# A change to a kernel

A Trainium2 kernel in raw Bass. Each change is traced through the code before it is run; then its result is given, and at the end why.

## The inputs

The reference program's inputs, by name, type and shape:

~~~text
x: float32 [4096, 128]
adj: float32 [4096, 4096]
L0_gnn_context: float32 [4096, 256]
L0_gnn_W_common: float32 [128, 256]
L0_gnn_w_left: float32 [128]
L0_gnn_b_left: float32 []
L0_gnn_w_right: float32 [128]
L0_gnn_b_right: float32 []
L0_ffn_Wr: float32 [128, 8]
L0_ffn_br: float32 [8]
L0_ffn_ln_g: float32 [8, 128]
L0_ffn_ln_b: float32 [8, 128]
L0_ffn_W1: float32 [8, 128, 512]
L0_ffn_b1: float32 [8, 512]
L0_ffn_W2: float32 [8, 512, 128]
L0_ffn_b2: float32 [8, 128]
~~~

## The kernel

This version passes the check below. Parts that the changes do not touch are left out, as marked.

~~~python
import concourse.bass as bass
from concourse import mybir
from contextlib import ExitStack
FP32 = mybir.dt.float32
FP32R = mybir.dt.float32r
U32 = mybir.dt.uint32
ALU = mybir.AluOpType
BF16 = mybir.dt.bfloat16
I32 = mybir.dt.int32
ACT = mybir.ActivationFunctionType
AX_X = mybir.AxisListType.X
P = 128
N = 4096
D = 128
T = N // P
KC = 256 // P
IT = 4
G = T // IT
GI = IT * P
JC = 512
C = N // JC
JB = JC // P
RING = 4
NB = N // P
E = 8
H = 512
HB = H // P
DA = D + 1
# ... lines 29 to 35 stand in the diff
POST_OWN = 26
ACT_OWN = 2
POOL_OWN = 19
# ... lines 39 to 45 stand in the diff
    def __init__(self, engine, sem):
        self.engine, self.sem, self.base, self.n = engine, sem, 0, 0
    def __call__(self, instruction):
        instruction.then_inc(self.sem, 1)
        self.n += 1
        self.wait()
    def mark(self, instruction):
        instruction.then_inc(self.sem, 1)
        self.n += 1
    def wait(self):
        self.engine.wait_ge(self.sem, self.base + self.n)
# ... lines 57 to 59 left out
    def leave(self, steps):
        assert self.n == self.per_step, (self.n, self.per_step)
        self.base, self.n = self.outside + steps * self.per_step, 0
def build(nc, x, adj, context, W_common, w_left, b_left, w_right, b_right,
          Wr, br, ln_g, ln_b, W1, b1, W2, b2, out):
    ctx = ExitStack()
    with ctx:
        def sb(name, shape, dt=FP32):
            return ctx.enter_context(nc.sbuf_tensor(name, shape, dt))
        def sem(name):
            return ctx.enter_context(nc.semaphore(name))
        routed_rows = nc.dram_tensor("routed_rows", (PADS + SPARE * TR, PW), FP32, kind="Internal").ap()
        results = nc.dram_tensor("results", (2 * N + (E + SPARE) * TR, D), FP32, kind="Internal").ap()
        ring = sb("adj_ring", [P, RING, IT, JC])
        mring = sb("mask_ring", [P, RING, IT, JC], BF16)
        xt = sb("x_rows", [P, T, D])
        xh_all = sb("x_norm_aug", [P, T, DA + 1])
        xh = xh_all[:, :, 0:DA]
        beta_row = sb("beta_row", [P, GI])
        wide = sb("wide", [P, 2 * E * H])
        ctx_sb = wide[:, :].rearrange("p (t k) -> p t k", t=T)
# ... lines 81 to 83 left out
        b2_row = sb("b2_row", [P, E * D])
# ... lines 85 to 91 left out
        before = sb("before", [P, P], BF16)
# ... lines 93 to 98 left out
        blr = sb("b_left_right", [P, 2])
        ctxT = sb("context_T", [P, 2, IT * P])
        lr = sb("left_right", [P, 2, T])
        rmax = sb("r_max", [P, 4])
        uv = sb("u_v_minus_u", [P, 3, T])
# ... lines 104 to 112 stand in the diff
        post_stats = sb("post_stats", [P, 2, IT, 6])
        pm = sb("post_mean_scratch", [P, 2, 8, IT])
        y1 = sb("y1", [P, IT, D])
        yT = sb("yT", [P, GI])
        lg = sb("logits", [P, IT, E])
# ... lines 118 to 131 left out
        hold = sb("hold", [P, 1])
        dest = sb("dest", [P, T, 2])
        pay = sb("payload", [P, IT, 2, PW])
        padt = sb("padding", [P, 2 * E, PW])
# ... lines 136 to 139 left out
        kk = sb("tile_numbers", [P, NT])
        cmp = sb("tile_past_expert", [P, 2, E, NT])
# ... lines 142 to 149 left out
        yb = sb("y_biased", [P, 2, 2, D])
        yo = sb("y_out", [P, 4, 2, D])
        w1e = sb("w1_of_tile", [P, 2, 2, H], FP32R)
        hT = sb("hidden_T", [P, 2, HB, TR])
        flat = ring[:].rearrange("p a b c -> p (a b c)")
        w1_hi = flat[:, 0:E * H]
        res = flat.rearrange("p (k t d) -> p k t d", k=2, t=T)
        ps = ctx.enter_context(nc.psum_tensor("psum", [P, 8, 512], FP32))
        SUMS, TURN, Y_T, BETA = 0, 2, 6, 7
        psH, psX, psY = 0, 4, 6
        ld_small, ld_x, ld_w = sem("ld_small"), [sem(f"ld_x{k}") for k in range(T // XT)], sem("ld_w")
        ld_ctx = [sem(f"ld_ctx{k}") for k in range(T // CT)]
        ld_bias = sem("ld_bias")
        adj_ld = [sem(f"adj_loaded{k}") for k in range(RING)]
        consts, rows_sb, dots = sem("consts_ready"), sem("folded_rows_sb"), sem("dots")
        dve_own, act_own, pool_own, pool_held = sem("dve_own"), sem("act_own"), sem("pool_own"), sem("pool_held")
        folded, folded_sb = sem("folded"), sem("folded_sb")
        ctxT_ps, ctxT_sb, ctxT_used = sem("ctxT_ps"), sem("ctxT_sb"), sem("ctxT_used")
        rowmax, allmax, u_ready, beta_in, beta_ok = (sem(n) for n in ("rowmax", "allmax", "u_ready", "beta_in", "beta_ok"))
        diag_ready, brow_ps = sem("diag_ready"), sem("brow_ps")
        var_ready, rstd_ready = sem("var_ready"), sem("rstd_ready")
        tested, turned, t_ready, masked, p_free = (sem(n) for n in ("adj_tested", "adj_turned", "t_ready", "masked", "p_free"))
        sums_free, first_sums = sem("sums_free"), sem("first_sums_done")
        y_ready, yT_ps, yT_sb, lg_ps, lg_in, lg_exp = (sem(n) for n in ("y_ready", "yT_ps", "yT_sb", "lg_ps", "lg_in", "lg_exp"))
        rden_ok, relu_ok, x_new, stats_ok, norm_ok = (sem(n) for n in ("rden_ok", "relu_ok", "x_new", "stats_ok", "norm_ok"))
        xn_ready, pay_ready, either_ok, rank_ps, slot_ok, scattered = (sem(n) for n in ("xn_ready", "pay_ready", "either_ok", "rank_ps", "slot_ok", "scattered"))
        lnb_ps, bias_ready, table_ok, pads_out = sem("lnb_ps"), sem("bias_ready"), sem("table_ok"), sem("pads_out")
        xs_ld = [sem(f"rows_loaded{k}") for k in range(4)]
        x_turned, xT_sb = sem("x_turned"), sem("xT_sb")
# ... lines 179 to 184 stand in the diff
        res_ld, summed, stored = [sem(f"results_loaded{k}") for k in range(4)], sem("summed"), sem("stored")
        adj_v = adj.rearrange("(g i p) (c j) -> g c p i j", p=P, i=IT, j=JC)
        out_v = out.rearrange("(t p) d -> p t d", p=P)
        context_v = context.rearrange("(t p) k -> p t k", p=P)
        x_v = x.rearrange("(t p) d -> p t d", p=P)
# ... lines 190 to 204 stand in the diff
        @block.sync
        def _(sp):
            def load(g, c):
                sp.dma_start(ring[:, c % RING], adj_v[g, c]).then_inc(adj_ld[c % RING], 16)
            sp.dma_start(wlr[:, 0:1], w_left.rearrange("(h o) -> h o", o=1)).then_inc(ld_small, 16)
            sp.dma_start(wlr[:, 1:2], w_right.rearrange("(h o) -> h o", o=1)).then_inc(ld_small, 16)
            sp.dma_start(wc_sb[:], W_common).then_inc(ld_small, 16)
            for col, b in ((0, b_left), (1, b_right)):
                sp.dma_start(blr[:, col:col + 1], b.rearrange("(a o) -> a o", a=1).broadcast_to([P, 1])).then_inc(ld_small, 16)
            def context_in(k):
                at = slice(CT * k, CT * (k + 1))
                sp.dma_start(ctx_sb[:, at], context_v[:, at]).then_inc(ld_ctx[k], 16)
            def x_in(k):
                at = slice(XT * k, XT * (k + 1))
                sp.dma_start(xt[:, at], x_v[:, at]).then_inc(ld_x[k], 16)
# ... lines 220 to 225 left out
            x_in(1)
            load(0, 1)
            x_in(2)
            load(0, 2)
# ... lines 230 to 236 stand in the diff
                    load(g + (1 if c >= C - RING else 0), (c + RING) % C)
            loads(0, False)
            sp.wait_ge(ctxT_ps, PAIRS)
            sp.wait_ge(dots, 1)
            sp.dma_start(w1.rearrange("p (e h) -> p e h", e=E), W1.rearrange("e d h -> d e h")).then_inc(ld_w, 16)
            sp.dma_start(w2.rearrange("p (e k d) -> p e k d", e=E, k=HB), W2.rearrange("e (k p) d -> p e k d", p=P)).then_inc(ld_w, 16)
            with sp.Fori(1, G - 1) as g:
                loads(g, False)
            loads(G - 1, True)
            sp.wait_ge(pads_known, 1)
            for e in range(E):
                at = sp.value_load(pad_at[0:1, e:e + 1], min_val=e * REGION, max_val=e * REGION + N)
                sp.dma_start(routed_rows[bass.ds(at, TR)].rearrange("(a p) w -> p a w", p=P), padt[:, 2 * e:2 * e + 2]).then_inc(pads_out, 16)
            sp.wait_ge(pads_out, 16 * E)
            sp.wait_ge(table_ok, 1)
            sp.wait_ge(scattered, 16 * 2 * T)
            def rows_in(h, q):
                if not (isinstance(h, int) and h == 0):
                    sp.wait_ge(row_info, 4 * h + (q - 3))
                at = sp.value_load(table[0:1, 1, bass.ds(4 * h + q, 1)], min_val=0, max_val=PADS + (SPARE - 1) * TR)
# ... lines 257 to 263 stand in the diff
                                 results[o * N + k * 8 * P:o * N + (k + 1) * 8 * P].rearrange("(t p) d -> p t d", p=P)).then_inc(res_ld[k], 16)
            for k in range(4):
                sp.wait_ge(summed, k + 1)
                sp.dma_start(out_v[:, 8 * k:8 * k + 8], res[:, 0, 8 * k:8 * k + 8]).then_inc(stored, 16)
            sp.wait_ge(stored, 16 * 4)
        @block.gpsimd
        def _(pool):
            own = Count(pool, pool_own)
            for c, (s, n) in enumerate(((masked, DEEP), (p_free, DEEP), (turned, DEEP * JB), (sums_free, 2))):
# ... lines 273 to 275 left out
            own.mark(nc.gpsimd.memset(onesb[:], 1.0))
            for t, value in ((quarter_d, D / 4.0), (inverse_d, 1.0 / D), (eps, EPS)):
                own.mark(nc.gpsimd.memset(t[:], value))
            own(nc.gpsimd.memset(padt[:], 0.0))
            for dst, src, op in ((ident, ones, ALU.is_equal), (identb, onesb, ALU.is_equal)):
                nc.gpsimd.affine_select(out=dst[:], in_=src[:], compare_op=op, fill=0.0, base=0,
                                        pattern=[[-1, P]], channel_multiplier=1).then_inc(consts, 1)
            nc.gpsimd.memset(half[:], -0.5).then_inc(consts, 1)
            nc.gpsimd.affine_select(out=before[:], in_=onesb[:], compare_op=ALU.is_gt, fill=0.0, base=0,
                                    pattern=[[1, P]], channel_multiplier=-1).then_inc(consts, 1)
            nc.gpsimd.memset(xh[:, :, D:DA], 1.0).then_inc(consts, 1)
            for t, pattern, base, mult in ((iota8[:], [[1, E]], 0, 0), (region0[:], [[REGION, E]], 0, 0), (carry[:], [[REGION, E]], 0, 0),
                                           (kk[:], [[1, NT]], 0, 0)):
                nc.gpsimd.iota(t, pattern=pattern, base=base, channel_multiplier=mult,
                               allow_small_or_imprecise_dtypes=True).then_inc(consts, 1)
            nc.gpsimd.iota(dest[:], pattern=[[P, T], [N, 2]], base=0, channel_multiplier=1,
# ... lines 292 to 303 stand in the diff
                nc.gpsimd.tensor_tensor(diag[:], ident[:].unsqueeze(1).broadcast_to([P, IT, P]),
                                        beta[:, bass.ds(IT * g, IT)].unsqueeze(2).broadcast_to([P, IT, P]), ALU.mult).then_inc(diag_ready, 1)
            pool.wait_ge(beta_ok, 1)
            diagonal(0)
            pool.dma_start(wr_sb[:], Wr).then_inc(ld_bias, 16)
            with nc.allow_non_contiguous_dma(reason="1024 elements each"):
                pool.dma_start(gcol[:], ln_g.rearrange("e d -> d e")).then_inc(ld_bias, 16)
                pool.dma_start(bcol[:], ln_b.rearrange("e d -> d e")).then_inc(ld_bias, 16)
            pool.dma_start(br_row[:], br.rearrange("(a e) -> a e", a=1).broadcast_to([P, E])).then_inc(ld_bias, 16)
            pool.dma_start(b2_row[:], b2.rearrange("(a e) d -> a (e d)", a=1).broadcast_to([P, E * D])).then_inc(ld_bias, 16)
# ... lines 314 to 320 stand in the diff
            nc.gpsimd.memset(held[:, 0:1], 0.0).then_inc(pool_held, 1)
# ... lines 322 to 343 stand in the diff
                                            in_=pay[:, i, k], in_offset=None).then_inc(scattered, 16)
            def add_to_x(g):
                pool.wait_ge(relu_ok, g + 1)
                nc.gpsimd.tensor_tensor(xt[:, bass.ds(IT * g, IT)], xt[:, bass.ds(IT * g, IT)], y1[:], ALU.add).then_inc(x_new, 1)
            def destinations(g):
                own(nc.gpsimd.tensor_copy(pay[:, :, :, D], dest[:, bass.ds(IT * g, IT)]))
                pool.wait_ge(xn_ready, g + 1)
                pool.wait_ge(slot_ok, g + 1)
# ... lines 352 to 363 stand in the diff
            def last_power(k):
                pool.wait_ge(last_var, k + 1)
                nc.gpsimd.tensor_tensor(pm[:, k, 6], pm[:, k, 3], half[:, 0:IT], ALU.pow).then_inc(norm_ok, 2)
            next_diagonal(0)
            pool.wait_ge(spares_out, 16)
            nc.gpsimd.iota(padt[:, :, D], pattern=[[P, 2 * E]], base=2 * N, channel_multiplier=1,
                           allow_small_or_imprecise_dtypes=True).then_inc(consts, 1)
            post(0, rows_before=False)
            with pool.Fori(1, G - 2) as g:
                own.enter(g - 1, POOL_OWN)
# ... lines 374 to 382 stand in the diff
            scatter(G - 2, 2)
            last_power(0)
            scatter(G - 2, 3)
            pool.wait_ge(scattered, 16 * 2 * IT * (G - 1))
            last_power(1)
            destinations(G - 1)
            for i in range(IT):
                scatter(G - 1, i)
            def send(h, q):
                pool.wait_ge(y_gated, 4 * h + (q + 1))
                carry_wait(4 * h + (q + G))
                for a in range(2):
                    pool.indirect_dma_start(out=results, out_offset=bass.IndirectOffsetOnAxis(ap=dq[:, q, a:a + 1], axis=0),
                                            in_=yo[:, q, a], in_offset=None).then_inc(sent[q], 16)
            steps(pool, send)
        @block.scalar
        def _(act):
# ... lines 400 to 402 left out
            for n in range(PAIRS):
# ... lines 404 to 408 left out
            nc.scalar.activation(uv[:, 0], lr[:, 1], ACT.Exp, bias=rmax[:, 2:3]).then_inc(u_ready, 1)
            nc.scalar.activation(uv[:, 1], lr[:, 1], ACT.Exp, bias=rmax[:, 3:4], scale=SLOPE).then_inc(u_ready, 1)
            act.wait_ge(beta_in, 1)
            nc.scalar.activation(beta[:], lR[:], ACT.Exp, scale=SLOPE - 1.0).then_inc(beta_ok, 1)
# ... lines 413 to 418 left out
            def post_relu(g):
                act.wait_ge(rden_ok, g + 1)
                for i in range(IT):
                    last = nc.scalar.activation(y1[:, i], gsum[:, i, 0:D], ACT.Relu, scale=rden[:, i:i + 1])
                last.then_inc(relu_ok, 1)
            def post_norm(g, last=False):
                if last:
                    act.wait_ge(last_bias, 1)
                else:
                    act.wait_ge(norm_ok, 4 * g + 2)
                for i in range(IT):
                    last = nc.scalar.activation(y1[:, i], xt[:, bass.ds(IT * g + i, 1)].rearrange("p a d -> p (a d)"), ACT.Identity,
                                                scale=pm[:, 0, 6, i:i + 1], bias=pm[:, 0, 7, i:i + 1])
# ... lines 432 to 435 left out
            def post_tokens(g, last=False):
                if last:
                    act.wait_ge(last_bias, 2)
                else:
                    act.wait_ge(norm_ok, 4 * g + 4)
                for i in range(IT):
                    last = nc.scalar.activation(pay[:, i, 0, 0:D], y1[:, i], ACT.Identity,
                                                scale=pm[:, 1, 6, i:i + 1], bias=pm[:, 1, 7, i:i + 1])
                own(last)
                nc.scalar.activation(pay[:, :, 1, 0:D], pay[:, :, 0, 0:D], ACT.Copy).then_inc(xn_ready, 1)
            def post_exp(g):
# ... lines 447 to 452 stand in the diff
                nc.scalar.activation(w1[:, at], w1[:, at], ACT.Copy, scale=gcol[:, e:e + 1]).then_inc(w1_scaled, 1)
            def high_w1(e):
                act.wait_ge(tested, (G - 1) * C + (C - RING + e * H // (IT * JC) + 1))
                act.wait_ge(w1_scaled, e + 1)
                at = slice(e * H, (e + 1) * H)
                nc.scalar.activation(w1_hi[:, at].bitcast(FP32R), w1[:, at], ACT.Copy).then_inc(w1_high, 1)
            def group(g, before_it, last=False):
                act.wait_ge(brow_ps, g + 1)
                if before_it:
                    act.wait_ge(t_ready, g * NB)
                own(nc.scalar.activation(beta_row[:], ps[:, BETA], ACT.Copy))
# ... lines 464 to 469 stand in the diff
                        high_w1(b - (NB - E))
                    act.wait_ge(masked, g * NB + (b + 1))
                    nc.scalar.activation(tbuf[:, b % DEEP], beta_row[:], ACT.Relu, bias=uv[:, 2, b:b + 1],
                                         scale=uv[:, 1, b:b + 1]).then_inc(t_ready, 1)
            group(0, False)
            with act.Fori(1, G - 1) as g:
                own.enter(g - 1, ACT_OWN)
                group(g, True)
                own.leave(G - 2)
            group(G - 1, True, last=True)
            save_sums(G - 1)
            post_relu(G - 1)
            post_norm(G - 1, last=True)
            post_T(G - 1)
            post_exp(G - 1)
            post_tokens(G - 1, last=True)
            def turn_out(h, q):
# ... lines 487 to 489 left out
                nc.scalar.activation(xT_hi[:, q % 2], ps[:, psX + q % 2, 0:TR], ACT.Copy).then_inc(xT_sb, 1)
            def gelu(h, q):
# ... lines 492 to 495 left out
                for j in range(HB):
                    last = nc.scalar.activation(hT[:, q % 2, j], ps[:, psH + 2 * (q % 2) + j // 2, (j % 2) * TR:(j % 2 + 1) * TR],
                                                ACT.Gelu, bias=b1c[:, bass.ds(e * HB + j, 1)])
# ... lines 499 to 509 left out
        def _(dve):
            own = Count(dve, dve_own)
            def centre(a, n):
                v = [stats[:, a:a + n, k] for k in range(6)]
                m = [ms[:, k, a:a + n] for k in range(6)]
                own.mark(nc.vector.tensor_tensor(m[0], v[1], v[4], ALU.add))
                own.mark(nc.vector.tensor_tensor(m[1], v[1], v[4], ALU.subtract))
                own(nc.vector.tensor_tensor(m[2], v[2], v[5], ALU.add))
                own.mark(nc.vector.tensor_scalar(m[3], m[0], 0.5, None, ALU.mult))
                own(nc.vector.tensor_tensor(m[5], m[1], m[1], ALU.mult))
                own(nc.vector.scalar_tensor_tensor(m[0], m[5], D / 4.0, m[2], ALU.mult, ALU.add))
# ... lines 521 to 548 stand in the diff
                own.mark(nc.vector.tensor_scalar(lr[:, o, 2 * PAIRS:T], lr[:, o, 2 * PAIRS:T], blr[:, o:o + 1], None, ALU.add))
                own.mark(nc.vector.tensor_scalar(lr[:, o, 0:2 * PAIRS],
                                                 ps[:, 0, 0:4 * PAIRS].rearrange("p (t o) -> p o t", o=2)[:, o],
                                                 blr[:, o:o + 1], None, ALU.add))
            own.wait()
            nc.vector.tensor_reduce(rmax[:, 0:1], lr[:, 1], AX_X, ALU.max).then_inc(rowmax, 1)
            dve.wait_ge(allmax, 1)
            own.mark(nc.vector.tensor_scalar(rmax[:, 2:3], rmax[:, 1:2], -1.0, None, ALU.mult))
            nc.vector.tensor_scalar(rmax[:, 3:4], rmax[:, 1:2], -SLOPE, None, ALU.mult).then_inc(allmax, 1)
# ... lines 558 to 574 stand in the diff
                dve.wait_ge(sums_free, 2 * g + 4)
                nc.vector.reciprocal(rden[:], gsum[:, :, D]).then_inc(rden_ok, 1)
            def post_stats_of(g, k, i):
                if i == 0:
                    dve.wait_ge(y_ready if k else x_new, g + 1)
                    nc.vector.memset(hold[:], 0.0)
                for n in (i, i + 1):
                    ins = nc.vector.bn_stats(post_stats[:, k, n], y1[:, n] if k else xt[:, IT * g + n])
                    own.mark(ins)
                if i == 2:
                    own.wait()
                    nc.vector.memset(hold[:], 0.0).then_inc(stats_ok, 1)
            def post_logits(g):
                dve.wait_ge(lg_ps, g + 1)
                own.mark(nc.vector.tensor_tensor(lg[:], ps[:, Y_T, 0:IT * E].rearrange("p (i e) -> p i e", i=IT),
                                                 br_row[:].unsqueeze(1).broadcast_to([P, IT, E]), ALU.add))
            def post_logits_max(g):
                own.wait()
                own(nc.vector.tensor_reduce(rtop[:], lg[:], AX_X, ALU.max))
                nc.vector.tensor_tensor(lgs[:], lg[:], rtop[:].unsqueeze(2).broadcast_to([P, IT, E]), ALU.subtract).then_inc(lg_in, 1)
            def post_top(g):
                dve.wait_ge(lg_exp, g + 1)
                nc.vector.memset(hold[:], 0.0)
                for i in range(IT):
                    own.mark(nc.vector.max(top[:, i], lg[:, i]))
            def post_which(g):
                own.wait()
                nc.vector.memset(hold[:], 0.0)
# ... lines 603 to 605 left out
            def post_chosen(g):
                dve.wait_ge(norm_ok, 4 * g + 3)
                own.wait()
# ... lines 609 to 611 left out
                nc.vector.tensor_tensor(either[:], chosen[:, :, 0], chosen[:, :, 1], ALU.add).then_inc(either_ok, 1)
# ... lines 613 to 620 left out
            def post_slots_out(g):
                own.wait()
                own(nc.vector.tensor_reduce(slotf[:], picked[:], AX_X, ALU.add))
                nc.vector.tensor_copy(slot[:], slotf[:]).then_inc(slot_ok, 1)
            def low_w1(e):
                at = slice(e * H, (e + 1) * H)
                dve.wait_ge(w1_high, e + 1)
                nc.vector.tensor_tensor(w1[:, at].bitcast(FP32R), w1[:, at], w1_hi[:, at], ALU.subtract).then_inc(w1_split, 1)
            def post_x(g):
                dve.wait_ge(relu_ok, g + 1)
                rows = slice(IT * g, IT * (g + 1))
                nc.vector.tensor_tensor(xt[:, rows], xt[:, rows], y1[:], ALU.add).then_inc(x_new, 1)
            def post_moments(g, k):
                post_stats_of(g, k, 0)
                post_stats_of(g, k, 2)
                v = [post_stats[:, k, :, n] for n in range(6)]
                m = [pm[:, k, n] for n in range(8)]
                own.mark(nc.vector.tensor_tensor(m[0], v[1], v[4], ALU.add))
                own.mark(nc.vector.tensor_tensor(m[1], v[1], v[4], ALU.subtract))
                own(nc.vector.tensor_tensor(m[2], v[2], v[5], ALU.add))
                own.mark(nc.vector.tensor_scalar(m[5], m[0], -0.5, None, ALU.mult))
                own(nc.vector.tensor_tensor(m[3], m[1], m[1], ALU.mult))
                own(nc.vector.scalar_tensor_tensor(m[4], m[3], D / 4.0, m[2], ALU.mult, ALU.add))
                nc.vector.tensor_scalar(m[3], m[4], 1.0 / D, EPS, ALU.mult, ALU.add).then_inc(last_var, 1)
                dve.wait_ge(norm_ok, 4 * g + (2 * k + 1))
                nc.vector.tensor_tensor(m[7], m[5], m[6], ALU.mult).then_inc(last_bias, 1)
            services = {3: post_sums,
                        8: lambda g: post_stats_of(g, 0, 0), 9: lambda g: post_stats_of(g, 0, 2),
# ... lines 649 to 664 stand in the diff
                    dve.wait_ge(t_ready, g * NB + (b + 1))
                    dve.wait_ge(p_free, g * NB + (b + 1))
                    nc.vector.scalar_tensor_tensor(pbuf[:, b % DEEP], tbuf[:, b % DEEP], uv[:, 0, b:b + 1],
                                                   ps[:, TURN + b % DEEP].bitcast(BF16)[:, 0:GI],
                                                   ALU.add, ALU.mult).then_inc(masked, 1)
            group(0, True, False)
            dve.wait_ge(ld_bias, 6 * 16)
            dve.wait_ge(consts, 10)
            with dve.Fori(1, G - 1) as g:
                own.enter(g - 1, POST_OWN)
                group(g, False, False)
                own.leave(G - 2)
            group(G - 1, False, True)
            post_sums(G - 1)
            dve.wait_ge(lnb_ps, E)
            nc.vector.tensor_tensor(b1c[:], b1c[:], ps[:, BETA, 0:E * HB], ALU.add).then_inc(bias_ready, 1)
# ... lines 681 to 688 stand in the diff
            own.wait()
            nc.vector.tensor_copy(pad_at[:], carry[:]).then_inc(pads_known, 1)
            own(nc.vector.tensor_tensor(ntile[:, 0], carry[:], region0[:], ALU.subtract))
            own(nc.vector.tensor_scalar(ntile_i[:, 0], ntile[:, 0], float(TR - 1), None, ALU.add))
            own(nc.vector.tensor_scalar(ntile_i[:, 1], ntile_i[:, 0], TR.bit_length() - 1, None, ALU.logical_shift_right))
            own(nc.vector.tensor_copy(ntile[:, 1], ntile_i[:, 1]))
            own.mark(nc.vector.tensor_scalar(ntile[:, 2], ntile[:, 1], -float(TR), float(REGION), ALU.mult, ALU.add))
            own(nc.vector.tensor_copy(ntile[:, 3, 0:1], ntile[:, 1, 0:1]))
            for e in range(1, E):
                own(nc.vector.tensor_tensor(ntile[:, 3, e:e + 1], ntile[:, 3, e - 1:e], ntile[:, 1, e:e + 1], ALU.add))
            wideband = [P, E, NT]
            own(nc.vector.tensor_tensor(cmp[:, 0], kk[:].unsqueeze(1).broadcast_to(wideband),
                                        ntile[:, 3].unsqueeze(2).broadcast_to(wideband), ALU.is_ge))
            own(nc.vector.tensor_tensor(cmp[:, 1], cmp[:, 0], ntile[:, 2].unsqueeze(2).broadcast_to(wideband), ALU.mult))
            for k in range(2):
                own.mark(nc.vector.tensor_reduce(tab[:, k], cmp[:, k].rearrange("p e n -> p n e"), AX_X, ALU.add))
            own.wait()
# ... lines 706 to 711 stand in the diff
                    dve.wait_ge(h_ps, 4 * h + (q - 1))
                nc.vector.tensor_copy(w1e[:, q % 2, 0], w1_hi[:, bass.ds(e * H, H)])
                nc.vector.tensor_copy(w1e[:, q % 2, 1], w1[:, bass.ds(e * H, H)]).then_inc(w1_there, 1)
            def low_part(h, q):
                dve.wait_ge(xT_sb, 4 * h + (q + 1))
                nc.vector.tensor_tensor(xT_lo[:, q % 2], ps[:, psX + q % 2, 0:TR], xT_hi[:, q % 2].bitcast(FP32), ALU.subtract).then_inc(x_low, 1)
            def info(h, q):
                if not (isinstance(h, int) and h == 0):
                    dve.wait_ge(sent[q], 32 * h)
                dve.wait_ge(xs_ld[q], 16 * h + 16)
                nc.vector.tensor_copy(dq[:, q], xs[:, q, :, D])
                nc.vector.tensor_copy(gq[:, q], xs[:, q, :, D + 1]).then_inc(row_info, 1)
            def out_y(h, q):
                e = dve.value_load(table[0:1, 0, bass.ds(4 * h + q, 1)], min_val=0, max_val=E - 1)
                dve.wait_ge(row_info, 4 * h + (q + 1))
                dve.wait_ge(y_ps, 4 * h + (q + 1))
                own(nc.vector.tensor_tensor(yb[:, q % 2], ps[:, psY + q % 2, 0:2 * D].rearrange("p (a d) -> p a d", a=2),
                                            b2_row[:, bass.ds(e * D, D)].unsqueeze(1).broadcast_to([P, 2, D]), ALU.add))
                nc.vector.tensor_tensor(yo[:, q], yb[:, q % 2], gq[:, q].unsqueeze(2).broadcast_to([P, 2, D]), ALU.mult).then_inc(y_gated, 1)
# ... lines 731 to 734 left out
            def step(h, q):
                info(h, q)
                if exists(h, q - 1):
                    out_y(h - (1 if q == 0 else 0), (q - 1) % 4)
                if exists(h, q + 2):
# ... lines 740 to 746 stand in the diff
                own(nc.vector.tensor_tensor(res[:, 0, at], res[:, 0, at], res[:, 1, at], ALU.add))
                nc.vector.tensor_tensor(res[:, 0, at], res[:, 0, at], xt[:, at], ALU.add).then_inc(summed, 1)
        @block.tensor
        def _(pe):
# ... lines 751 to 759 left out
            pe.wait_ge(consts, 2)
# ... lines 761 to 768 left out
            for n in range(PAIRS):
                if n % 2 == 0:
                    pe.wait_ge(ld_ctx[2 * n // CT], 16)
# ... lines 772 to 780 left out
            context_dot(PAIRS - 1)
# ... lines 782 to 784 left out
            def turn(g, b):
                c = b // JB
                if b % JB == 0:
                    pe.wait_ge(tested, g * C + (c + 1))
                pe.wait_ge(masked, g * NB + (b + 1))
                for i in range(IT):
# ... lines 791 to 798 stand in the diff
                    at = ps[:, SUMS + i // 2, (i % 2) * DA:(i % 2 + 1) * DA]
                    last = nc.tensor.matmul(at, pbuf[:, b % DEEP, i * P:(i + 1) * P], xh[:, b],
                                            start=(b == 0 and i % 2 == 0), stop=(b == NB - 1), skip_group_check=True)
                    if b == NB - 1 and i == 1:
                        last.then_inc(first_sums, 1)
                last.then_inc(p_free, 1)
# ... lines 805 to 814 left out
            def post_ranks(g):
                pe.wait_ge(either_ok, g + 1)
                for i in range(IT + 1):
                    at = ps[:, Y_T, 64 + i * E:64 + (i + 1) * E]
                    parts = [(onesb, j) for j in range(i)] + ([(before, i)] if i < IT else [])
                    for n, (m, j) in enumerate(parts):
                        last = nc.tensor.matmul(at, m[:], either[:, j], start=(n == 0), stop=(n == len(parts) - 1))
                last.then_inc(rank_ps, 1)
            def group(g, first, last):
# ... lines 824 to 830 stand in the diff
                        if b == 19:
                            post_logits(g - 1)
                        if b == 28:
                            post_ranks(g - 1)
                    if b == 20 and not last:
# ... lines 836 to 849 left out
            with pe.Fori(1, G - 1) as g:
                group(g, False, False)
            group(G - 1, False, True)
            post_T(G - 1)
            post_logits(G - 1)
            post_ranks(G - 1)
# ... lines 856 to 862 left out
            def up(h, q):
# ... lines 864 to 867 left out
                for j in range(HB):
                    at = ps[:, psH + 2 * (q % 2) + j // 2, (j % 2) * TR:(j % 2 + 1) * TR]
# ... lines 870 to 913 left out
~~~

## The check

Each version is built for the chip and then run in the instruction-level simulator with its race detector on. The run must end, and the outputs must be finite and agree with the reference within bounds. A version can fail by a data race, a semaphore race, a deadlock, NaN or inf, wrong values, a read of memory that it has not written, or a refusal by the build. The simulator fills memory that was never written with NaN and refuses most reads of bytes that still belong to an earlier tile. The race detector takes semaphore waits and drains, with what follows from them, as order. Queue order serves between TensorE's matmuls and transposes, except in the row-tile case below; on another engine it does not order a compute instruction's write after an earlier compute instruction's read, whatever the distance. It also counts as data races, when nothing orders them, two engines on one PSUM bank and 32-partition quadrant, reads included; two matmuls from different row tiles of one tiling mode into one bank and quadrant; and two Pool instructions in which different Q7 cores both read or both write the same 16 partitions, the cores being counted from each operand's start partition. A wait on an engine's compute instruction covers its earlier compute instructions. Most reads of SBUF or PSUM bytes last written under another tensor's name are refused, padding included.

## Change 1, to the kernel above

~~~diff
--- before.py
+++ after.py
@@ -29,7 +29,7 @@
 SLOPE = 0.2
 EPS = 1e-5
 CT = 4
-PAIRS = 6
+PAIRS = 7
 XT = 8
 DEEP = 4
 AHEAD = 3
@@ -39,7 +39,8 @@
 PW = D + 2
 TR = 2 * P
 REGION = N + TR
-NT = 40
+NT = 2 * N // TR + E - 1
+LAST4 = (NT - 1) // 4
 PADS = E * REGION
 SPARE = NT - 2 * N // TR
 class Count:
@@ -104,9 +105,9 @@
         lR = sb("left_plus_R", [P, T])
         beta = sb("beta", [P, T])
         stats = sb("stats", [P, T, 6])
-        ms = sb("mean_scratch", [P, 6, T])
+        ms = sb("mean_scratch", [P, 8, T])
         half = sb("minus_half", [P, T])
-        quarter_d, inverse_d, eps = (sb(n, [P, IT]) for n in ("quarter_d", "inverse_d", "eps"))
+        quarter_d, inverse_d, eps = (sb(n, [P, XT]) for n in ("quarter_d", "inverse_d", "eps"))
         wr_sb = sb("w_router", [P, E])
         br_row = sb("br_row", [P, E])
         iota8 = sb("iota8", [P, E])
@@ -179,6 +180,7 @@
         w1_here, w1_high, w1_split, x_low = sem("w1_here"), sem("w1_high"), sem("w1_split"), sem("x_low")
         w1_there, last_var, last_bias = sem("w1_there"), sem("last_var"), sem("last_bias")
         w1_scaled, pads_known = sem("w1_scaled"), sem("pads_known")
+        x_stats, x_norm_ok, xh_ok = sem("x_stats"), sem("x_norm_ok"), sem("xh_ok")
         h_ps, h_gelu, spares_set, spares_out = sem("h_ps"), sem("h_gelu"), sem("spares_set"), sem("spares_out")
         y_ps, y_bias, y_gated, row_info = sem("y_ps"), sem("y_bias"), sem("y_gated"), sem("row_info")
         sent = [sem(f"result_sent{k}") for k in range(4)]
@@ -190,15 +192,15 @@
         def steps(engine, body, own=None, per_step=0):
             for q in range(4):
                 body(0, q)
-            with engine.Fori(1, NT // 4 - 1) as h:
+            with engine.Fori(1, LAST4) as h:
                 if own:
                     own.enter(h - 1, 4 * per_step)
                 for q in range(4):
                     body(h, q)
                 if own:
-                    own.leave(NT // 4 - 2)
-            for q in range(4):
-                body(NT // 4 - 1, q)
+                    own.leave(LAST4 - 1)
+            for q in range(NT - 4 * LAST4):
+                body(LAST4, q)
         def exists(h, q):
             return not (isinstance(h, int) and not 0 <= 4 * h + q < NT)
         block = ctx.enter_context(nc.Block())
@@ -230,7 +232,7 @@
             x_in(3)
             load(0, 3)
             sp.wait_ge(spares_set, 1)
-            sp.dma_start(routed_rows[PADS:PADS + SPARE * TR].rearrange("(j p) w -> p j w", p=P), padt[:]).then_inc(spares_out, 16)
+            sp.dma_start(routed_rows[PADS:PADS + SPARE * TR].rearrange("(j p) w -> p j w", p=P), padt[:, 0:2 * SPARE]).then_inc(spares_out, 16)
             def loads(g, last):
                 for c in range(C - RING if last else C):
                     sp.wait_ge(tested, g * C + (c + 1))
@@ -257,7 +259,7 @@
                 sp.dma_start(xs[:, q], routed_rows[bass.ds(at, TR)].rearrange("(a p) w -> p a w", p=P)).then_inc(xs_ld[q], 16)
             steps(sp, rows_in)
             for q in range(4):
-                sp.wait_ge(sent[q], 32 * (NT // 4))
+                sp.wait_ge(sent[q], 32 * ((NT - q + 3) // 4))
             for k in range(4):
                 for o in range(2):
                     sp.dma_start(res[:, o, 8 * k:8 * k + 8],
@@ -292,12 +294,25 @@
                            allow_small_or_imprecise_dtypes=True).then_inc(consts, 1)
             nc.gpsimd.iota(padt[:, :, D], pattern=[[P, 2 * E]], base=2 * N + TR * E, channel_multiplier=1,
                            allow_small_or_imprecise_dtypes=True).then_inc(spares_set, 1)
-            def x_rstd(k):
-                pool.wait_ge(var_ready, k + 1)
+            def moments(v, m, n, ready, k):
+                own.mark(nc.gpsimd.tensor_tensor(m[0], v[1], v[4], ALU.add))
+                own(nc.gpsimd.tensor_tensor(m[1], v[1], v[4], ALU.subtract))
+                own.mark(nc.gpsimd.tensor_tensor(m[2], v[2], v[5], ALU.add))
+                own(nc.gpsimd.tensor_tensor(m[3], m[1], m[1], ALU.mult))
+                own.mark(nc.gpsimd.tensor_tensor(m[5], m[0], half[:, 0:n], ALU.mult))
+                own(nc.gpsimd.tensor_tensor(m[4], m[3], quarter_d[:, 0:n], ALU.mult))
+                own(nc.gpsimd.tensor_tensor(m[3], m[4], m[2], ALU.add))
+                own(nc.gpsimd.tensor_tensor(m[4], m[3], inverse_d[:, 0:n], ALU.mult))
+                own(nc.gpsimd.tensor_tensor(m[3], m[4], eps[:, 0:n], ALU.add))
+                nc.gpsimd.tensor_tensor(m[6], m[3], half[:, 0:n], ALU.pow).then_inc(ready, 1)
+                pool.wait_ge(ready, k + 1)
+                nc.gpsimd.tensor_tensor(m[7], m[5], m[6], ALU.mult).then_inc(ready, 1)
+            def x_moments(k):
+                pool.wait_ge(x_stats, k + 1)
                 at = slice(XT * k, XT * (k + 1))
-                nc.gpsimd.tensor_tensor(ms[:, 5, at], ms[:, 4, at], half[:, at], ALU.pow).then_inc(rstd_ready, 1)
-            pool.wait_ge(consts, 3)
-            x_rstd(0)
+                moments([stats[:, at, n] for n in range(6)], [ms[:, n, at] for n in range(8)], XT, x_norm_ok, 2 * k - 2)
+            pool.wait_ge(var_ready, 1)
+            nc.gpsimd.tensor_tensor(ms[:, 5, 0:XT], ms[:, 4, 0:XT], half[:, 0:XT], ALU.pow).then_inc(rstd_ready, 1)
             pool.wait_ge(rowmax, 1)
             nc.gpsimd.partition_all_reduce(rmax[:, 1:2], rmax[:, 0:1], P, bass.bass_isa.ReduceOp.max).then_inc(allmax, 1)
             def diagonal(g):
@@ -314,7 +329,7 @@
             with nc.allow_non_contiguous_dma(reason="4096 elements"):
                 pool.dma_start(b1c[:].rearrange("p (e j) -> p e j", e=E), b1.rearrange("e (j p) -> p e j", p=P)).then_inc(ld_bias, 16)
             for k in range(1, T // XT):
-                x_rstd(k)
+                x_moments(k)
             def carry_wait(done):
                 pool.wait_ge(pool_held, done + 1)
                 nc.gpsimd.tensor_tensor(held[:, 0:1], held[:, 0:1], held[:, 0:1], ALU.mult).then_inc(pool_held, 1)
@@ -322,22 +337,9 @@
             def next_diagonal(g):
                 pool.wait_ge(brow_ps, g + 1)
                 diagonal(g + 1)
-            def moments(g, k):
-                v = [post_stats[:, k, :, n] for n in range(6)]
-                m = [pm[:, k, n] for n in range(8)]
+            def post_moments(g, k):
                 pool.wait_ge(stats_ok, 2 * g + (k + 1))
-                own.mark(nc.gpsimd.tensor_tensor(m[0], v[1], v[4], ALU.add))
-                own(nc.gpsimd.tensor_tensor(m[1], v[1], v[4], ALU.subtract))
-                own.mark(nc.gpsimd.tensor_tensor(m[2], v[2], v[5], ALU.add))
-                own(nc.gpsimd.tensor_tensor(m[3], m[1], m[1], ALU.mult))
-                own.mark(nc.gpsimd.tensor_tensor(m[5], m[0], half[:, 0:IT], ALU.mult))
-                own(nc.gpsimd.tensor_tensor(m[4], m[3], quarter_d[:], ALU.mult))
-                own(nc.gpsimd.tensor_tensor(m[3], m[4], m[2], ALU.add))
-                own(nc.gpsimd.tensor_tensor(m[4], m[3], inverse_d[:], ALU.mult))
-                own(nc.gpsimd.tensor_tensor(m[3], m[4], eps[:], ALU.add))
-                nc.gpsimd.tensor_tensor(m[6], m[3], half[:, 0:IT], ALU.pow).then_inc(norm_ok, 1)
-                pool.wait_ge(norm_ok, 4 * g + (2 * k + 1))
-                nc.gpsimd.tensor_tensor(m[7], m[5], m[6], ALU.mult).then_inc(norm_ok, 1)
+                moments([post_stats[:, k, :, n] for n in range(6)], [pm[:, k, n] for n in range(8)], IT, norm_ok, 4 * g + 2 * k)
             def scatter(g, i):
                 for k in range(2):
                     pool.indirect_dma_start(out=routed_rows, out_offset=bass.IndirectOffsetOnAxis(ap=slot[:, i, k:k + 1], axis=0),
@@ -352,12 +354,12 @@
                 carry_wait(g)
             def post(g, rows_before=True, diagonal_too=True):
                 add_to_x(g)
-                moments(g, 0)
+                post_moments(g, 0)
                 if diagonal_too:
                     next_diagonal(g + 1)
                 if rows_before:
                     pool.wait_ge(scattered, 16 * 2 * IT * g)
-                moments(g, 1)
+                post_moments(g, 1)
                 destinations(g)
                 for i in range(IT):
                     scatter(g, i)
@@ -374,9 +376,9 @@
                 post(g)
                 own.leave(G - 3)
             add_to_x(G - 2)
-            moments(G - 2, 0)
+            post_moments(G - 2, 0)
             pool.wait_ge(scattered, 16 * 2 * IT * (G - 2))
-            moments(G - 2, 1)
+            post_moments(G - 2, 1)
             destinations(G - 2)
             scatter(G - 2, 0)
             scatter(G - 2, 1)
@@ -447,6 +449,12 @@
                 act.wait_ge(lg_in, g + 1)
                 nc.scalar.activation(lg[:], lgs[:], ACT.Exp).then_inc(lg_exp, 1)
             services = {2: save_sums, 7: post_relu, 17: post_norm, 21: post_T, 25: post_tokens, 27: post_exp}
+            LN_NORMAL = {b + n: 8 * k + 2 * n for k, b in ((1, 6), (2, 13), (3, 21)) for n in range(4)}
+            def normal_x(t):
+                if t % XT == 0:
+                    act.wait_ge(x_norm_ok, 2 * (t // XT))
+                for t in (t, t + 1):
+                    nc.scalar.activation(xh[:, t, 0:D], xt[:, t], ACT.Identity, scale=ms[:, 6, t:t + 1], bias=ms[:, 7, t:t + 1]).then_inc(xh_ok, 1)
             def scale_w1(e):
                 act.wait_ge(lnb_ps, e + 1)
                 at = slice(e * H, (e + 1) * H)
@@ -464,6 +472,8 @@
                 for b in range(NB):
                     if before_it and b in services:
                         services[b](g - 1)
+                    if not before_it and b in LN_NORMAL:
+                        normal_x(LN_NORMAL[b])
                     if last and 12 <= b < 12 + E:
                         scale_w1(b - 12)
                     if last and b >= NB - E:
@@ -521,28 +531,41 @@
                 nc.vector.tensor_scalar(m[4], m[0], 1.0 / D, EPS, ALU.mult, ALU.add).then_inc(var_ready, 1)
             dve.wait_ge(folded, 1)
             nc.vector.tensor_copy(wck[:].rearrange("p k o -> p (k o)"), ps[:, 1, 0:2 * KC]).then_inc(folded_sb, 1)
-            def stats_of(k):
-                dve.wait_ge(ld_x[k], 16)
-                for t in range(XT * k, XT * (k + 1)):
+            def stats_of(t):
+                dve.wait_ge(ld_x[t // XT], 16)
+                for t in range(t, t + XT // 2):
                     own.mark(nc.vector.bn_stats(stats[:, t], xt[:, t]))
-                own.wait()
-                centre(XT * k, XT)
-            def normal(k):
-                dve.wait_ge(rstd_ready, k + 1)
-                for t in range(XT * k, XT * (k + 1)):
+                if (t + 1) % XT == 0:
+                    own.wait()
+                    nc.vector.memset(hold[:], 0.0).then_inc(x_stats, 1)
+            def first_normal():
+                dve.wait_ge(rstd_ready, 1)
+                for t in range(XT):
                     own.mark(nc.vector.tensor_scalar(xh[:, t, 0:D], xt[:, t], ms[:, 3, t:t + 1], ms[:, 5, t:t + 1],
                                                      ALU.subtract, ALU.mult))
                 own.wait()
+            def test(g, c, k):
+                if k == 0:
+                    dve.wait_ge(adj_ld[c % RING], 16 * (g * (C // RING) + (c // RING + 1)))
+                    dve.wait_ge(turned, g * NB + (c + 1) * JB)
+                at = slice(k * IT // 2, (k + 1) * IT // 2)
+                ins = nc.vector.tensor_scalar(mring[:, c % RING, at], ring[:, c % RING, at], 0.0, None, ALU.is_gt)
+                if k == 1:
+                    ins.then_inc(tested, 1)
             dve.wait_ge(rows_sb, 1)
             for t in range(2 * PAIRS, T):
                 if t == 20:
                     stats_of(0)
-                if t % CT == 0:
+                    stats_of(XT // 2)
+                    centre(0, XT)
+                if t % CT == 0 or t == 2 * PAIRS:
                     dve.wait_ge(ld_ctx[t // CT], 16)
                 for o in range(2):
                     own(nc.vector.scalar_tensor_tensor(junk[:], ctx_sb[:, t], 1.0, wrows[:, o], ALU.mult, ALU.mult,
                                                        accum_out=lr[:, o, t:t + 1]))
             nc.vector.memset(hold[:], 0.0).then_inc(dots, 1)
+            test(0, 0, 0)
+            test(0, 0, 1)
             dve.wait_ge(ctxT_used, PAIRS)
             dve.wait_ge(ld_small, 5 * 16)
             for o in (1, 0):
@@ -558,17 +581,7 @@
             nc.vector.tensor_scalar(lR[:], lr[:, 0], rmax[:, 1:2], 0.0, ALU.add, ALU.max).then_inc(beta_in, 1)
             dve.wait_ge(u_ready, 1)
             nc.vector.tensor_scalar(uv[:, 2], uv[:, 0], -1.0, None, ALU.mult).then_inc(u_ready, 1)
-            def test(g, c, k):
-                if k == 0:
-                    dve.wait_ge(adj_ld[c % RING], 16 * (g * (C // RING) + (c // RING + 1)))
-                    dve.wait_ge(turned, g * NB + (c + 1) * JB)
-                at = slice(k * IT // 2, (k + 1) * IT // 2)
-                ins = nc.vector.tensor_scalar(mring[:, c % RING, at], ring[:, c % RING, at], 0.0, None, ALU.is_gt)
-                if k == 1:
-                    ins.then_inc(tested, 1)
-            test(0, 0, 0)
-            test(0, 0, 1)
-            normal(0)
+            first_normal()
             test(0, 1, 0)
             test(0, 1, 1)
             def post_sums(g):
@@ -649,16 +662,15 @@
                         16: lambda g: post_stats_of(g, 1, 0), 17: lambda g: post_stats_of(g, 1, 2),
                         22: post_logits, 23: post_logits_max, 25: post_top, 26: post_which, 27: post_chosen,
                         30: post_slots, 31: post_slots_out}
+            LN_STATS = {0: 8, 1: 12, 6: 16, 7: 20, 14: 24, 15: 28}
             def group(g, first, last):
                 for b in range(NB):
                     c = b // JB + 2
                     if b % JB >= 2 and not (last and c >= C):
                         test(g + c // C, c % C, b % JB - 2)
                     if first:
-                        if b in (0, 5, 10):
-                            stats_of(b // 5 + 1)
-                        if b in (3, 8, 13):
-                            normal(b // 5 + 1)
+                        if b in LN_STATS:
+                            stats_of(LN_STATS[b])
                     elif b in services:
                         services[b](g - 1)
                     dve.wait_ge(turned, g * NB + (b + 1 + DEEP * JB))
@@ -681,8 +693,7 @@
             post_x(G - 1)
             for k in range(2):
                 post_moments(G - 1, k)
-                for e in range(4 * k, 4 * k + 4):
-                    low_w1(e)
+                low_w1(k)
             for b in sorted(services):
                 if b >= 22:
                     services[b](G - 1)
@@ -706,6 +717,8 @@
             own.mark(nc.vector.scalar_tensor_tensor(tab[:, 2], kk[:], float(TR), tab[:, 1], ALU.mult, ALU.add))
             own(nc.vector.tensor_scalar(table[:, 0], tab[:, 0], float(E - 1), None, ALU.min))
             nc.vector.tensor_copy(table[:, 1], tab[:, 2]).then_inc(table_ok, 1)
+            for e in range(2, E):
+                low_w1(e)
             def fetch_w1(h, q):
                 e = dve.value_load(table[0:1, 0, bass.ds(4 * h + q, 1)], min_val=0, max_val=E - 1)
                 if not (isinstance(h, int) and 4 * h + q < 2):
@@ -740,7 +753,7 @@
                     fetch_w1(h + (q + 2) // 4, (q + 2) % 4)
                     low_part(h + (q + 2) // 4, (q + 2) % 4)
             steps(dve, step, own, 1)
-            out_y(NT // 4 - 1, 3)
+            out_y(LAST4, NT - 4 * LAST4 - 1)
             for k in range(4):
                 at = slice(8 * k, 8 * k + 8)
                 dve.wait_ge(res_ld[k], 32)
@@ -791,8 +804,10 @@
                     last = nc.tensor.transpose(ps[:, TURN + b % DEEP].bitcast(BF16)[:, i * P:(i + 1) * P],
                                                mring[:, c % RING, i, (b % JB) * P:(b % JB + 1) * P], identb[:])
                 last.then_inc(turned, 1)
-            def add_up(g, b):
+            def add_up(g, b, first):
                 pe.wait_ge(masked, g * NB + (b + 1 + DEEP))
+                if first and b >= XT:
+                    pe.wait_ge(xh_ok, b - XT + 1)
                 for i in range(IT):
                     if b == 0 and i % 2 == 0:
                         pe.wait_ge(sums_free, 2 * g + (i // 2 + 1))
@@ -824,7 +839,7 @@
                 for b in range(NB):
                     if not (last and b + AHEAD >= NB):
                         turn(g + (b + AHEAD) // NB, (b + AHEAD) % NB)
-                    add_up(g, b)
+                    add_up(g, b, first)
                     if not first:
                         if b == 17:
                             post_T(g - 1)
~~~

### Trace

1. Hunks in order.
 - `PAIRS` goes from 6 to 7. `NT` goes from 40 to 39, `LAST4` = 9 is new, and `SPARE` goes from 8 to 7.
 - `ms` grows to [P,8,T], and `quarter_d, inverse_d, eps` grow to [P,8].
 - Semaphores `x_stats`, `x_norm_ok` and `xh_ok` are new.
 - `steps`, the spare-row DMA and the `sent` waits are fitted to 39 tiles.
 - Pool: `moments` is made general, `x_moments` is new, `x_rstd` goes, and `pool.wait_ge(consts, 3)` goes.
 - ScalarE: `normal_x` writes `xh` tiles 8 to 31.
 - VectorE: `stats_of` works in halves, `first_normal` covers tiles 0 to 7, and `test(0,0)` comes earlier. `LN_STATS` sets the slots, and six `low_w1` calls move behind `table_ok`.
 - TensorE: `add_up` waits on `xh_ok`.

2. Tile count. NT = 32 + 7 = 39 and LAST4 = 38//4 = 9. The body runs h = 0, then 1 to 8, then q = 0, 1, 2 at h = 9, which is 4 + 32 + 3 = 39. `own.leave(8)` matches eight trips. Do the last steps fetch a missing tile? `exists(9, 2)` is 38 < 39, and `exists(9, 3)` is false. The closing `out_y(9, 2)` is tile 38. The `sent` waits are 32 times 10, 10, 10 and 9, equal to the sends per slot.

3. Spare rows. 7*256 = 1792 rows are 14*128, and `padt[:, 0:2 * SPARE]` has 14 blocks. Real tiles number 32 to 39, so an unused tile k reads `PADS` + 256*(k - total) with k - total at most 6. That equals `(SPARE - 1) * TR`. Skewed tails on TensorE and ScalarE lie in left-out lines.

4. PAIRS = 7. VectorE starts at t = 14, where `t == 2 * PAIRS` adds the wait on `ld_ctx[3]`; t = 16 waits on `ld_ctx[4]`. The dots read `ps[:, 0, 0:28]`, inside one bank. The SP waits `ctxT_ps >= 7` and `dots >= 1` still guard the reload of `wide`.

5. Earlier `test(0,0)`. It needs `adj_ld[0]` at 16 and `turned >= 4`, and priming gives 16. Could TensorE now overwrite bank 0 before VectorE reads the dots there? `turn` writes banks 2 to 5. The first bank 0 write, `add_up(0, 0)`, waits `masked >= 5`, which VectorE raises only after reading the dots.

6. Statistics. `stats_of(0)` ends at t = 3, with no mark. `stats_of(4)` ends at t = 7, waits on `own`, and raises `x_stats` to 1. In group 0, b = 1, 7 and 15 raise it to 2, 3 and 4. `x_moments(k)` waits for k + 1. Its `x_norm_ok` base is 0, 2, 4: the power makes 1, 3, 5, each waited for, and the product makes 2, 4, 6. `normal_x` at t = 8, 16, 24 waits 2, 4, 6. The operands are [P,8] fp32 in SBUF, legal on Pool.

7. `xh` hand-over. ScalarE at b = 6 writes tiles 8 and 9 (`xh_ok` 1, 2), at b = 7 tiles 10 and 11, at b = 13 tiles 16 and 17, and at b = 24 tiles 30 and 31 (24). `add_up` at b = 8 waits 1, at b = 31 waits 24. Can it lock? ScalarE at b = 13 needs the statistics VectorE makes at b = 7, and VectorE there needs ScalarE up to b = 7 and `add_up` up to b = 3. At b = 21 the statistics come from b = 15, which needs `add_up(11)`, whose tile was written at ScalarE b = 7. No cycle appears.

8. Later writes to `xt`. `add_to_x(2)` overwrites tiles 8 to 11, which `normal_x` reads. `pool.wait_ge(relu_ok, g + 1)` waits on a later ScalarE instruction, so those reads are covered. Own counts stay: `moments` has nine, twice, plus one in `destinations`, giving `POOL_OWN` 19. `normal_x` uses no `own`, so `ACT_OWN` stays 2.

9. `low_w1(2..7)` now runs after `table_ok`. `fetch_w1` reads the split `w1` on the same engine; any wait on `w1_split` in front of the first call is in left-out lines, so nothing rests on it.

10. The removed wait. Pool writes `half` with `nc.gpsimd.memset(half[:], -0.5).then_inc(consts, 1)`, the third increment of `consts`. The old code waited `consts >= 3` before the first power. Now `pool.wait_ge(var_ready, 1)` stands alone before `nc.gpsimd.tensor_tensor(ms[:, 5, 0:XT], ms[:, 4, 0:XT], half[:, 0:XT], ALU.pow)`. Does another wait cover the memset? The last Pool `own` wait, on `padt`, is before it. The next comes in `moments`, after the power.

11. Does `var_ready` imply it? VectorE's `centre(0, XT)` follows `ld_x[0]`, `ld_ctx[3]`, `ld_ctx[4]`, `folded` and `rows_sb`. The printed TensorE wait is `pe.wait_ge(consts, 2)`, covering the two identities and stopping one short of `half`. SP's `spares_set` wait would cover it, yet it comes after the printed `x` loads and feeds `spares_out`, which Pool waits for much later. No printed chain reaches the memset.

12. Does Pool order suffice? Each Q7 core takes its own 16 partitions of consecutive instructions in turn, so stale bytes here are unlikely in practice. The Trainium skill's GPSIMD page warns that completion gates only what waits on the semaphore and does not hold back the next Pool instruction. The check counts waits and drains, with what follows from them, as order, and between compute instructions of one engine grants queue order to TensorE alone, the row-tile case apart. The kernel waits even on distant same-engine reads, as in `out_y` on `row_info`. `ident` in `diagonal` stays covered through `consts >= 2`; `half` does not.

13. Weighing. Counts, tile limits and the `xh` hand-over close on printed lines. The one open place is the first power reading `half` after its covering wait was removed, present on every schedule. The forecast is a data race on `half`, tempered by several Pool instructions lying between write and read and by left-out start-up lines that might order them.

Verdict before the run: it fails with a data race (chance of passing: 42 in 100).

### Result

The version failed with a data race.

~~~text
RaceCondition: Single-core race (core 0)
READ(minus_half) without proper synchronization with prior op WRITE(minus_half) which is Pool instruction #18, but this READ is only synchronized with Pool instructions through #14.
Prior Instruction I-532 :  PL Memset out=[dt.float32@minus_half_set:[[32, 128], [1, 32]]] mode=Const constant=3204448256  update:S[consts_ready]++1
Current Instruction I-542 :  PL TensorTensor wait:S[var_ready]>=1 out=[dt.float32@mean_scratch_set+160:[[256, 128], [1, 8]]] in=[dt.float32@mean_scratch_set+128:[[256, 128], [1, 8]], dt.float32@minus_half_set:[[32, 128], [1, 8]]] op=AluOpType.pow  update:S[rstd_ready]++1
~~~

## Trying a fix

Step 10 found this: Pool instruction #18, the `minus_half` memset that is third on `consts_ready`, stays unordered before I-542's power, synchronized only through #14. Restoring `pool.wait_ge(consts, 3)` there also covers the later reads of `half` in `moments`.

~~~diff
--- before.py
+++ after.py
@@ -312,4 +312,5 @@
                 at = slice(XT * k, XT * (k + 1))
                 moments([stats[:, at, n] for n in range(6)], [ms[:, n, at] for n in range(8)], XT, x_norm_ok, 2 * k - 2)
+            pool.wait_ge(consts, 3)
             pool.wait_ge(var_ready, 1)
             nc.gpsimd.tensor_tensor(ms[:, 5, 0:XT], ms[:, 4, 0:XT], half[:, 0:XT], ALU.pow).then_inc(rstd_ready, 1)
~~~

The third increment of `consts` is the memset of `half`, and Pool has issued it before it waits, so the wait orders the first power and every later read of `half` and cannot lock. No count moves. The remaining risk is a second fault hidden behind this one, in the 39-tile tail or the moved `low_w1` calls, whose waits lie partly in left-out lines. Chance of passing: 84 in 100.

The patched version passed the check.

The run confirms that the restored wait orders the read of `half` and that no second fault shows in the simulator; the patched version was not run on a chip. It cures the fault with the line the old code had, and of change 1 it takes back only the removal of that wait. Any place after the memset and before the power would serve. The doubt about the 39-tile tail and the `low_w1` calls rested on left-out lines.

## Why change 1 failed

The rule comes from the check: on Pool, program order does not order a read after an earlier write, so a wait or a drain, or what follows from one, must cover the write. Before the change, `pool.wait_ge(consts, 3)` in front of the first `x_rstd` gave that order.

Chip harm is not settled. Both operands start at partition 0, so each Q7 core reads partitions it wrote itself, while the Trainium skill's GPSIMD page describes stale reads across different cores.

The trace in hindsight. Steps 10 and 11 decided it: the removed wait, the memset after the `padt` wait, and no printed chain through `var_ready`.

False words:
- Step 6, `stats_of(0)` "with no mark": it makes four `own.mark` calls; the wait on `own` and the `x_stats` increment are what is missing.

Step 7 names what the whole trips b = 7 and b = 15 need. The statistics stand before those trips' waits, so for the first, ScalarE up to b = 6 and `add_up(2)` are enough in place of b = 7 and b = 3, and for the second, `add_up(10)` in place of `add_up(11)`. The finding of no cycle holds either way. The patched version settles the tile count, the `xh` hand-over and the moved `low_w1` for the simulator. Steps 3 and 9 left skewed tails and the `w1_split` wait to unprinted lines.

To carry over. When a wait is removed, list the later accesses that it ordered, setup constants included, and find for each another wait or drain that orders it, directly or through a chain. On Pool, a read of what Pool itself wrote earlier needs one too.
